# Running the edge pipeline of the EGAT kernel continuously across block boundaries, with finer interleaving of products, leaky steps and exponentials

A Trainium2 kernel in raw Bass, reviewed for correctness before it was run.

## The reference

~~~python
import numpy as np
import jax
import jax.numpy as jnp
def _softmax(x, axis=-1):
    return jax.nn.softmax(x, axis=axis)
def _gelu(x):
    return jax.nn.gelu(x, approximate=True)
def _silu(x):
    return jax.nn.silu(x)
def _sigmoid(x):
    return jax.nn.sigmoid(x)
def _layernorm(x, axis=-1, eps=1e-05):
    m = jnp.mean(x, axis=axis, keepdims=True)
    v = jnp.var(x, axis=axis, keepdims=True)
    return (x - m) / jnp.sqrt(v + eps)
def _scatter_add(tgt, idx, src, axis=0):
    return tgt.at[idx].add(src)
def _segment_sum(src, seg, n):
    return jax.ops.segment_sum(src, seg, n)
kernel_name = 'mk_gnn_preln_d1_gnn_r32_a4e86e'
def setup_inputs(seed: int=0):
    np.random.seed(seed)
    _w = jnp.asarray
    def _rec_inputs():
        import jax
        import jax.numpy as jnp
        _gk = jax.random.key(seed)
        x = -0.0005121 + 1.001 * jax.random.normal(jax.random.fold_in(_gk, 1), (3125, 32), jnp.float32)
        _s = jax.random.randint(jax.random.fold_in(_gk, 2), (50000,), 0, 3125, jnp.int32)
        _d = jax.random.randint(jax.random.fold_in(_gk, 3), (50000,), 0, 3125, jnp.int32)
        _loop = jnp.arange(3125, dtype=jnp.int32)
        src = jnp.concatenate([_s, _d, _loop])
        dst = jnp.concatenate([_d, _s, _loop])
        _o = jnp.argsort(dst, stable=True)
        src = src[_o]
        dst = dst[_o]
        edge_attr_32 = -5.3897e-05 + 0.999841 * jax.random.normal(jax.random.fold_in(_gk, 12), (103125, 32), jnp.float32)
        return (x, src, dst, edge_attr_32)
    x, src, dst, edge_attr_32 = _rec_inputs()
    def _L0_gnn_setup():
        import jax, jax.numpy as jnp
        import numpy as np
        N = 3125
        E = 25000
        H = 4
        D = 32
        NL = 3
        DN = 32
        DE = 32
        def _egat_layer(nf, ef, src, dst, W_ni, W_nj, W_fij, W_node, attn, bias):
            f_ni = nf @ W_ni
            f_nj = nf @ W_nj
            f_fij = ef @ W_fij
            f_out = f_ni[src] + f_nj[dst] + f_fij + bias
            f_out = jax.nn.leaky_relu(f_out, 0.2).reshape(-1, H, D)
            e = jnp.einsum('ehd,hd->eh', f_out, attn)
            emax = jax.ops.segment_max(e, dst, num_segments=N)
            a = jnp.exp(e - emax[dst])
            denom = jax.ops.segment_sum(a, dst, num_segments=N)
            a = a / denom[dst]
            h = (nf @ W_node).reshape(-1, H, D)
            m = h[src] * a[:, :, None]
            h_out = jax.ops.segment_sum(m, dst, num_segments=N)
            return (h_out, f_out)
        key = jax.random.key(seed)
        ks = jax.random.split(key, 10)
        s = 1.0 / np.sqrt(DN)
        inp = {'nf': jax.random.normal(ks[0], (N, DN), jnp.float32), 'ef': jax.random.normal(ks[1], (E, DE), jnp.float32), 'src': jax.random.randint(ks[2], (E,), 0, N, jnp.int32), 'dst': jax.random.randint(ks[3], (E,), 0, N, jnp.int32), 'W_ni': jax.random.normal(ks[4], (NL, DN, H * D), jnp.float32) * s, 'W_nj': jax.random.normal(ks[5], (NL, DN, H * D), jnp.float32) * s, 'W_fij': jax.random.normal(ks[6], (NL, DE, H * D), jnp.float32) * s, 'W_node': jax.random.normal(ks[7], (NL, DN, H * D), jnp.float32) * s, 'attn': jax.random.normal(ks[8], (NL, H, D), jnp.float32) * s, 'bias': jnp.zeros((NL, H * D), jnp.float32)}
        return inp
    _L0_gnn_all = _L0_gnn_setup()
    _L0_gnn_in = {k: v for k, v in _L0_gnn_all.items() if k in ('W_ni', 'W_nj', 'W_fij', 'W_node', 'attn', 'bias')}
    del _L0_gnn_all
    return {'x': x, 'src': src, 'dst': dst, 'edge_attr_32': edge_attr_32, 'L0_gnn_W_ni': _L0_gnn_in['W_ni'], 'L0_gnn_W_nj': _L0_gnn_in['W_nj'], 'L0_gnn_W_fij': _L0_gnn_in['W_fij'], 'L0_gnn_W_node': _L0_gnn_in['W_node'], 'L0_gnn_attn': _L0_gnn_in['attn'], 'L0_gnn_bias': _L0_gnn_in['bias']}
def reference(x, src, dst, edge_attr_32, L0_gnn_W_ni, L0_gnn_W_nj, L0_gnn_W_fij, L0_gnn_W_node, L0_gnn_attn, L0_gnn_bias):
    import jax
    import jax.numpy as jnp
    def _L0_gnn_ref(nf, ef, src, dst, W_ni, W_nj, W_fij, W_node, attn, bias):
        import jax, jax.numpy as jnp
        import numpy as np
        N = 3125
        E = 25000
        H = 4
        D = 32
        NL = 3
        DN = 32
        DE = 32
        def _egat_layer(nf, ef, src, dst, W_ni, W_nj, W_fij, W_node, attn, bias):
            f_ni = nf @ W_ni
            f_nj = nf @ W_nj
            f_fij = ef @ W_fij
            f_out = f_ni[src] + f_nj[dst] + f_fij + bias
            f_out = jax.nn.leaky_relu(f_out, 0.2).reshape(-1, H, D)
            e = jnp.einsum('ehd,hd->eh', f_out, attn)
            emax = jax.ops.segment_max(e, dst, num_segments=N)
            a = jnp.exp(e - emax[dst])
            denom = jax.ops.segment_sum(a, dst, num_segments=N)
            a = a / denom[dst]
            h = (nf @ W_node).reshape(-1, H, D)
            m = h[src] * a[:, :, None]
            h_out = jax.ops.segment_sum(m, dst, num_segments=N)
            return (h_out, f_out)
        for l in range(NL):
            nfh, efh = _egat_layer(nf, ef, src, dst, W_ni[l], W_nj[l], W_fij[l], W_node[l], attn[l], bias[l])
            nf = nfh.mean(axis=1)
            ef = efh.mean(axis=1)
        return nf
    h = jnp.maximum(_layernorm(x, axis=-1), 0.0)
    x = x + _L0_gnn_ref(h, edge_attr_32, src, dst, L0_gnn_W_ni, L0_gnn_W_nj, L0_gnn_W_fij, L0_gnn_W_node, L0_gnn_attn, L0_gnn_bias)
    return x
_drawn_inputs = setup_inputs
def setup_inputs(seed=0):
    import zlib
    import numpy as np
    out = dict(_drawn_inputs(seed))
    spreads = {'L0_gnn_bias': (0.0, 0.8)}
    factors = {'edge_attr_32': 8.0,
     'L0_gnn_W_ni': 8.0,
     'L0_gnn_W_nj': 8.0,
     'L0_gnn_W_fij': 8.0,
     'L0_gnn_attn': 8.0}
    for name, (base, spread) in spreads.items():
        noise = np.random.default_rng([zlib.crc32(name.encode()), seed]).standard_normal(out[name].shape)
        drawn = base * np.exp(spread * noise) if base else spread * noise
        out[name] = jnp.asarray(drawn.astype(out[name].dtype))
    for name, factor in factors.items():
        out[name] = (out[name] * factor).astype(out[name].dtype)
    return out
~~~

## The kernel before

This version passed the check below.

Parts that the change does not touch are left out, as marked.

~~~python
from contextlib import ExitStack
import concourse.bass as bass
from concourse import mybir
F32 = mybir.dt.float32
I32 = mybir.dt.int32
ALU = mybir.AluOpType
ACT = mybir.ActivationFunctionType
AX = mybir.AxisListType
P = 128
TB = 68
GT = 4
BIG = 1e38
FAR = float(1 << 20)
def egat_kernel(nc, x, src, dst, edge_attr, W_ni, W_nj, W_fij, W_node, attn, bias, out):
    N, D = x.shape
    E = src.shape[0]
    L, H, _ = attn.shape
    HD = H * D
    C = D + 1
    HC = H * C
    K = C + 2 * D
    DST0, EF0 = C, C + D
    NB = -(-E // (P * TB))
    NB += NB % 2
    T = NB * TB
    NP = NB // 2
    NG = TB // GT
    FULL = E // T
    REST = E - FULL * T
    NQ = 125
    NCOL = N // NQ
    M = H + D
    assert NQ * NCOL == N and TB % GT == 0 and HD == P and FULL < P and E < P * T
    SLOPE = 0.2
    PAD = P * T - E
    PADR = 98
    assert PAD * D % PADR == 0 and PAD * D // PADR <= TB * HC
    nf_tab = nc.dram_tensor("nf_tab", (N, C), F32, kind="Internal").ap()
    ef_tab = nc.dram_tensor("ef_tab", (P * T, D), F32, kind="Internal").ap()
    edge_first = nc.dram_tensor("edge_first", (P * T, D), F32, kind="Internal").ap()
    u_tab = nc.dram_tensor("u_tab", (P * T, HC), F32, kind="Internal").ap()
    m_tab = nc.dram_tensor("m_tab", (P * T, H), F32, kind="Internal").ap()
    dst_tab = nc.dram_tensor("dst_tab", (P, T), F32, kind="Internal").ap()
    run_tab = nc.dram_tensor("run_tab", (N + 1, 1), F32, kind="Internal").ap()
# ... lines 45 to 48 left out
    with ExitStack() as ctx:
        def sb(name, shape, dt=F32):
            return ctx.enter_context(nc.sbuf_tensor(name, shape, dt))
        def ps(name, shape):
            return ctx.enter_context(nc.psum_tensor(name, shape, F32))
        def sem(name):
            return ctx.enter_context(nc.semaphore(name))
# ... lines 56 to 60 left out
        U = [sb(f"U{s}", [P, TB * HC]) for s in range(2)]
# ... lines 62 to 147 left out
        ef_spread = sem("ef_spread")
        dst_spread = sem("dst_spread")
        turned = sem("turned")
        xT_ready = sem("xT_ready")
# ... lines 152 to 154 left out
        o_ready = sem("o_ready")
        sc_ready = sem("sc_ready")
        ef_out = [sem(f"ef_out{s}") for s in range(2)]
        max_done = sem("max_done")
        expo_done = sem("expo_done")
        wts_ready = sem("wts_ready")
        prod_done = sem("prod_done")
        sums_done = sem("sums_done")
        u_out = [sem(f"u_out{s}") for s in range(2)]
        sliced = sem("sliced")
        normed = sem("normed")
        m_wide = sem("m_wide")
        m_turned = sem("m_turned")
        end_in = sem("end_in")
        j = sem("j")
        j_exp1 = sem("j_exp1")
        jw_turned = sem("jw_turned")
        u_in_ready = sem("u_in_ready")
        j_exp2 = sem("j_exp2")
        u_fixed = sem("u_fixed")
        z_in = sem("z_in")
        nd = sem("nd")
        s_turned = sem("s_turned")
        sT_ready = sem("sT_ready")
        n_ready = sem("n_ready")
        x_out = sem("x_out")
        passed = {e: sem(f"passed_{e}") for e in ("sp", "pool", "pe")}
        EFI = (16, 32)
        UI = (32, 16)
        DB = NQ
        LEAKY_EVERY = 8
        part_groups = [NG // 4 + (a < NG % 4) for a in range(4)]
        part_of = [a for a in range(4) for _ in range(part_groups[a])]
        groups = [range(g, min(g + GT, NCOL)) for g in range(0, NCOL, GT)]
        JS, NS = 11, 4
        WI = 16 * (4 + 2 * H)
        with nc.Block() as block:
            @block.sync
            def _(eng):
                eng.wait_ge(zeroed, 3)
                eng.dma_start(dcol[0:FULL, 1:T + 1],
                              dst[0:FULL * T].rearrange("(p t) -> p t", t=T)).then_inc(dst_in, 16)
                eng.dma_start(dcol[FULL:FULL + 1, 1:REST + 1],
                              dst[FULL * T:E].rearrange("(p t) -> p t", p=1)).then_inc(dst_in, 16)
                eng.dma_start(dcol[1:FULL + 1, 0:1],
                              dst[T - 1:FULL * T].rearrange("(p t) -> p t", t=1)[::T, :]
                              , allow_slow_non_contiguous=True).then_inc(dst_in, 16)
                eng.dma_start(src_sb[0:FULL, :],
                              src[0:FULL * T].rearrange("(p t) -> p t", t=T)).then_inc(src_in, 16)
                eng.dma_start(src_sb[FULL:FULL + 1, 0:REST],
                              src[FULL * T:E].rearrange("(p t) -> p t", p=1)).then_inc(src_in, 16)
                eng.dma_start(x_sb[:, :],
                              x.rearrange("(q b) d -> q (b d)", b=NCOL)).then_inc(x_in, 16)
                eng.wait_ge(prep, 1)
                eng.dma_start(dst_tab[:, :], U[1][:, 1:T + 1]).then_inc(dst_out, 16)
                eng.dma_start(ef_tab[0:FULL * T, :].rearrange("(p t) d -> p (t d)", t=T),
                              edge_attr[0:FULL * T, :].rearrange("(p t) d -> p (t d)", t=T)
                              ).then_inc(ef_out[0], 16)
                eng.dma_start(ef_tab[FULL * T:E, :], edge_attr[FULL * T:E, :]
                              ).then_inc(ef_out[1], 16)
                eng.wait_ge(prep, 12)
                eng.dma_start(run_tab[0:N, :].rearrange("(q b) o -> q (b o)", b=NCOL),
# ... lines 217 to 228 left out
                eng.dma_start(ef_tab[E:P * T, :].rearrange("a d -> (a d)")
                              .rearrange("(r w) -> r w", r=PADR),
                              U[1][0:PADR, 0:PAD * D // PADR]).then_inc(ef_out[1], 16)
                eng.wait_ge(u_out[0], UI[0])
                eng.wait_ge(u_out[1], UI[1])
                eng.wait_ge(ef_out[1], EFI[1])
                eng.sem_inc(first_zero, 1)
                with eng.Fori(0, L, 1) as l:
                    eng.wait_ge(w_used, l + 1)
                    eng.wait_ge(o_ready, l * (NB * NG) + 2)
                    eng.sem_inc(passed["sp"], 1)
                    lw = bass.ds(l, 1)
                    def one(ap):
                        return ap.rearrange("a b c -> (a b) c")
                    eng.dma_start(w_edge[0:D, :], one(W_ni[lw, :, :])).then_inc(w_in, 16)
# ... lines 244 to 246 left out
                    for h in range(H):
                        eng.dma_start(w_out[h * D:(h + 1) * D, h:h + 1],
                                      attn[lw, h, :].rearrange("a d -> d a"),
                                      allow_slow_non_contiguous=True).then_inc(w_in, 16)
                        eng.dma_start(w_node[h * D:(h + 1) * D, :],
                                      one(W_node[lw, :, h * D:(h + 1) * D])).then_inc(w_in, 16)
                    eng.wait_ge(nf_ready, l + 1)
                    eng.dma_start(nf_tab.rearrange("(q b) c -> q (b c)", b=NCOL), nf[:, :]
                                  ).then_inc(tab_out, 16)
                    eng.wait_ge(ef_out[0], l * (16 * NP) + EFI[0])
                    eng.sem_inc(passed["sp"], 1)
                    eng.wait_ge(ef_out[1], l * (16 * NP) + EFI[1])
                    eng.wait_ge(first_out, l * (16 * NCOL) + 16 * NCOL)
                    eng.sem_inc(passed["sp"], 1)
                    def load(k, col):
                        eng.wait_ge(ef_spread, k)
                        eng.dma_start(ef_st[:, :], ef_blk[:, bass.ds(col, TB * D)]
                                      ).then_inc(ef_in, 16)
                        eng.wait_ge(dst_spread, k * D)
                        eng.dma_start(first_st[:, :], first_blk[:, bass.ds(col, TB * D)]
                                      ).then_inc(first_in, 16)
                    def store(k, b):
                        s = k[1]
                        eng.wait_ge(sums_done, k[0] * HC + (l + (HC + 1)))
# ... lines 271 to 286 left out
                eng.wait_ge(x_out, 16)
                eng.wait_ge(ef_out[0], EFI[0] + 16 * NP * L)
                eng.wait_ge(ef_out[1], EFI[1] + 16 * NP * L)
            @block.gpsimd
            def _(eng):
                eng.iota(jw[:, 0:P].bitcast(I32), pattern=[[1, P]], base=0, channel_multiplier=-1
                         ).then_inc(made, 1)
# ... lines 294 to 314 left out
                with eng.Fori(0, L, 1) as l:
# ... lines 316 to 329 left out
                    with eng.Fori(0, NP, 1) as i:
                        for s in range(2):
                            k = l * NB + i * 2 + s
                            eng.wait_ge(turned, k * NG + NG)
                            eng.wait_ge(prod_done, k + 1)
                            eng.tensor_copy(idx[s][:, :],
                                            src_sb[:, bass.ds((i * 2 + s) * TB, TB)]
# ... lines 337 to 339 left out
                            for t in range(TB):
                                eng.indirect_dma_start(rows[s][:, t * K:t * K + C], None,
# ... lines 342 to 344 left out
                                                       ).then_inc(
                                                           src_rows[s][part_of[t // GT]], 16)
                    eng.wait_ge(u_out[0], l * (32 * NP) + (UI[0] + 32 * NP))
                    eng.wait_ge(u_out[1], l * (32 * NP) + (UI[1] + 32 * NP))
                    eng.sem_inc(passed["pool"], 1)
                    eng.indirect_dma_start(u_end[:, :], None, u_tab[:, :],
                                           bass.IndirectOffsetOnAxis(ap=end_get[:, 0:1], axis=0)
                                           ).then_inc(end_in, 16)
                    eng.indirect_dma_start(m_end[:, :], None, m_tab[:, :],
                                           bass.IndirectOffsetOnAxis(ap=end_get[:, 0:1], axis=0)
                                           ).then_inc(end_in, 16)
                    eng.wait_ge(j, l * JS + JS)
                    eng.sem_inc(passed["pool"], 1)
                    eng.indirect_dma_start(u_tab[:, :],
                                           bass.IndirectOffsetOnAxis(ap=end_put[:, 0:1], axis=0),
                                           u_end[:, :], None,
                                           bounds_check=P * T - 1, oob_is_err=False
                                           ).then_inc(u_fixed, 16)
                    eng.wait_ge(u_fixed, l * 16 + 16)
                    eng.sem_inc(passed["pool"], 1)
                    for b in range(NCOL):
                        eng.indirect_dma_start(U[0][0:NQ, b * HC:(b + 1) * HC], None,
                                               u_tab[:, :],
                                               bass.IndirectOffsetOnAxis(
                                                   ap=last_idx[:, b:b + 1], axis=0)
                                               ).then_inc(z_in, 16)
            @block.tensor
            def _(eng):
                eng.wait_ge(prep, 3)
                eng.transpose(f_ps[0][:, 0:P], jwT[:, 0:P], ident[:, :]).then_inc(lasts_t, 1)
                eng.sem_inc(turned, 2 * NG)
                eng.sem_inc(f_ready, 2)
                eng.sem_inc(o_ready, 2)
                with eng.Fori(0, L, 1) as l:
                    eng.wait_ge(w_in, l * WI + WI)
                    eng.sem_inc(passed["pe"], 1)
                    def turn(k, i, s, g):
                        n, y = k * NG + g, (s * NG + g) % 2
                        a = part_of[g]
                        w = 16 * GT * part_groups[a]
                        if g == 0 or part_of[g - 1] != a:
                            eng.wait_ge(src_rows[s][a], (l * NP + i) * w + w)
                        eng.wait_ge(xT_ready, n + 1)
                        for u in range(GT):
                            t = g * GT + u
                            mm = eng.transpose(xT_ps[y][0:K, u * P:(u + 1) * P],
                                               rows3[s][:, t, :], ident[:, :])
                        mm.then_inc(turned, 1)
                    def edges(k, s, g):
                        n, y = k * NG + g, (s * NG + g) % 2
                        eng.wait_ge(xT_ready, n + 3)
                        eng.wait_ge(lr_ready, n + 1)
                        eng.matmul(f_ps[y][:, :], w_edge[:, :], xT[y][0:K, :],
                                   start=True, stop=True).then_inc(f_ready, 1)
                    def scores(k, s, g):
                        n, y = k * NG + g, (s * NG + g) % 2
                        eng.wait_ge(lr_ready, n + 3)
                        eng.wait_ge(sc_ready, n * 2 + 2)
                        for u in range(GT):
                            mm = eng.matmul(o_ps[y][:, u * M:(u + 1) * M],
                                            lr[y][:, u * P:(u + 1) * P], w_out[:, :],
                                            start=True, stop=True)
                        mm.then_inc(o_ready, 1)
                    with eng.Fori(0, NP, 1) as i:
                        for s in range(2):
                            k = l * NB + i * 2 + s
                            eng.wait_ge(dst_spread, k * D + 2 * D)
                            eng.wait_ge(ef_spread, k + 2)
                            for g in range(NG + 3):
                                if g < NG:
                                    turn(k, i, s, g)
                                if 1 <= g <= NG:
                                    edges(k, s, g - 1)
                                if g >= 3:
                                    scores(k, s, g - 3)
                    eng.wait_ge(m_wide, l * H + H)
                    for h in range(H):
                        mm = eng.transpose(f_ps[0][:, h * P:(h + 1) * P],
                                           m_spread[:, h * P:(h + 1) * P], ident[:, :])
                    mm.then_inc(m_turned, 1)
                    eng.wait_ge(j, l * JS + 4)
                    for h in range(H):
                        mm = eng.transpose(f_ps[1][:, h * P:(h + 1) * P],
                                           jw[:, h * P:(h + 1) * P], ident[:, :])
                    mm.then_inc(jw_turned, 1)
                    eng.wait_ge(j, l * JS + 5)
                    for h in range(H):
                        mm = eng.matmul(o_ps[0][:, h * C:(h + 1) * C],
                                        jwT[:, h * P:(h + 1) * P],
                                        U3[1][:, TB - 1, h * C:(h + 1) * C],
                                        start=True, stop=True)
                    mm.then_inc(u_in_ready, 1)
                    eng.wait_ge(nd, l * NS + 3)
                    def node_turn(n):
                        if n >= 2:
                            eng.wait_ge(sT_ready, l * len(groups) + (n - 1))
                        for u, b in enumerate(groups[n]):
                            mm = eng.transpose(xT_ps[n % 2][:, u * DB:(u + 1) * DB],
                                               U[1][0:NQ, b * HD:(b + 1) * HD],
                                               ident[0:NQ, 0:NQ])
                        mm.then_inc(s_turned, 1)
                    node_turn(0)
                    for n in range(len(groups)):
                        if n + 1 < len(groups):
                            node_turn(n + 1)
                        eng.wait_ge(sT_ready, l * len(groups) + (n + 1))
                        for u, b in enumerate(groups[n]):
                            mm = eng.matmul(n_ps[0:NQ, b * D:(b + 1) * D],
                                            xT[n % 2][:, u * DB:(u + 1) * DB], w_mean[:, :],
                                            start=True, stop=True)
                        mm.then_inc(n_ready, 1)
            @block.scalar
            def _(eng):
                eng.sem_inc(xT_ready, 2)
                eng.sem_inc(sc_ready, 4)
                eng.sem_inc(ef_spread, 1)
                eng.wait_ge(normed, 5)
                eng.activation(var, var, ACT.Sqrt).then_inc(rooted, 1)
                with eng.Fori(0, L, 1) as l:
                    def spread(k, s):
                        eng.wait_ge(ef_in, k * 16 + 16)
                        eng.wait_ge(turned, k * NG + NG)
                        eng.activation(rows3[s][:, :, EF0:K],
                                       ef_st[:, :].rearrange("p (t d) -> p t d", d=D),
                                       ACT.Copy).then_inc(ef_spread, 1)
                    def take_xT(k, s, g):
                        n, y = k * NG + g, (s * NG + g) % 2
                        eng.wait_ge(turned, n + 2 * NG + 1)
                        eng.wait_ge(f_ready, n + 1)
                        eng.activation(xT[y][0:K, :], xT_ps[y][0:K, :], ACT.Copy
                                       ).then_inc(xT_ready, 1)
                    def lower(k, s, g):
                        n, y = k * NG + g, (s * NG + g) % 2
                        eng.wait_ge(f_ready, n + 3)
                        eng.wait_ge(lr_ready, n + 1)
                        eng.activation(f_low[y][:, :], f_ps[y][:, :], ACT.Copy, scale=SLOPE
                                       ).then_inc(f_low_ready, 1)
                    def take_scores(k, s, g):
                        n, y = k * NG + g, (s * NG + g) % 2
                        eng.wait_ge(o_ready, n + 3)
                        o3 = o_ps[y][:, 0:GT * M].rearrange("p (t m) -> p t m", m=M)
                        eng.activation(sc[s][:, g * GT * H:(g + 1) * GT * H]
                                       .rearrange("p (t h) -> p t h", h=H),
                                       o3[:, :, 0:H], ACT.Copy).then_inc(sc_ready, 1)
                        eng.activation(ef_new[s][:, g * GT * D:(g + 1) * GT * D]
                                       .rearrange("p (t d) -> p t d", d=D),
                                       o3[:, :, H:M], ACT.Copy).then_inc(sc_ready, 1)
                    def block_steps(i, s, last):
                        k = l * NB + i * 2 + s
                        eng.wait_ge(prod_done, k + 1)
                        eng.wait_ge(ef_out[s], (l * NP + i) * 16 + EFI[s])
                        for g in range(NG + 3):
                            if g < NG:
                                take_xT(k, s, g)
                            if 1 <= g <= NG:
                                lower(k, s, g - 1)
                            if g >= 3:
                                take_scores(k, s, g - 3)
                        eng.wait_ge(sc_ready, k * (2 * NG) + (2 * NG + 4))
                        eng.dma_start(ef_blk[:, bass.ds((i * 2 + s) * (TB * D), TB * D)],
                                      ef_new[s][:, :]).then_inc(ef_out[s], 16)
                        if not last:
                            spread(k + 1, 1 - s)
                        eng.wait_ge(expo_done, k * 3 + 3)
                        eng.activation(wts[:, :, :], expo[:, :, :], ACT.Exp).then_inc(wts_ready, 1)
                    spread(l * NB, 0)
                    with eng.Fori(0, NP - 1, 1) as i:
                        for s in range(2):
                            block_steps(i, s, False)
                    block_steps(NP - 1, 0, False)
                    block_steps(NP - 1, 1, True)
                    eng.wait_ge(j, l * JS + 3)
                    eng.activation(jw[:, :], jw[:, :], ACT.Exp).then_inc(j_exp1, 1)
                    eng.wait_ge(j, l * JS + 8)
                    eng.activation(j_wts[:, :, :], j_exp[:, :, :], ACT.Exp).then_inc(j_exp2, 1)
                    for n in range(len(groups)):
                        w = len(groups[n]) * DB
                        eng.wait_ge(s_turned, l * len(groups) + (n + 1))
                        if n >= 2:
                            eng.wait_ge(n_ready, l * len(groups) + (n - 1))
                        eng.activation(xT[n % 2][:, 0:w], xT_ps[n % 2][:, 0:w], ACT.Copy
                                       ).then_inc(sT_ready, 1)
            @block.vector
            def _(eng):
                def wide(ap, shape):
                    return ap.broadcast_to(shape)
                eng.memset(dcol, N).then_inc(zeroed, 1)
                eng.memset(src_sb[:, :], 0).then_inc(zeroed, 1)
                eng.wait_ge(zeroed, 2)
                eng.memset(dcol[0:1, 0:1], -1).then_inc(zeroed, 1)
                eng.memset(u_end[:, :], float(E)).then_inc(zeroed, 1)
                eng.sem_inc(lr_ready, 2)
                eng.sem_inc(prod_done, 2)
                eng.sem_inc(dst_spread, D)
                eng.wait_ge(dst_in, 48)
                eng.tensor_copy(dcolf, dcol).then_inc(prep, 1)
                eng.wait_ge(made, 3)
                eng.tensor_scalar(ident[:, :], xmp, 0.0, None, ALU.is_equal).then_inc(prep, 1)
                eng.wait_ge(prep, 1)
                eng.tensor_copy(jwT[:, 0:P], wide(dcolf[:, T:T + 1], [P, P])).then_inc(prep, 1)
                eng.tensor_tensor(same[:, :], dcolf[:, 1:T + 1], dcolf[:, 0:T], ALU.is_equal
                                  ).then_inc(prep, 1)
                eng.wait_ge(prep, 4)
                eng.tensor_scalar(cut[:, :], same[:, :], -1.0, BIG, ALU.add, ALU.mult
                                  ).then_inc(prep, 1)
                eng.tensor_copy(node_f, first_idx[:, :]).then_inc(prep, 1)
# ... lines 551 to 591 left out
                eng.wait_ge(normed, 1)
                eng.tensor_scalar(mean, mean, 1.0 / D, None, ALU.mult).then_inc(normed, 1)
                eng.wait_ge(normed, 2)
                mean_w = wide(mean.rearrange("q (b o) -> q b o", o=1), wide_q)
                var_w = wide(var.rearrange("q (b o) -> q b o", o=1), wide_q)
                eng.tensor_tensor(xc, x3, mean_w, ALU.subtract).then_inc(normed, 1)
                eng.wait_ge(normed, 3)
                eng.tensor_tensor(xsq, xc, xc, ALU.mult).then_inc(normed, 1)
                eng.wait_ge(normed, 4)
                eng.tensor_reduce(var, xsq, AX.X, ALU.add).then_inc(prep, 1)
                eng.wait_ge(prep, 16)
                eng.tensor_scalar(var, var, 1.0 / D, 1e-5, ALU.mult, ALU.add).then_inc(normed, 1)
                eng.wait_ge(rooted, 1)
                eng.reciprocal(var, var).then_inc(normed, 1)
                eng.wait_ge(normed, 6)
                eng.tensor_tensor(xc, xc, var_w, ALU.mult).then_inc(normed, 1)
                eng.wait_ge(normed, 7)
                eng.memset(nf3[:, :, D:C], 1.0)
# ... lines 610 to 621 left out
                eng.scalar_tensor_tensor(last_idx[:, :], next_f, -1.0, has_edge[:, :],
                                         ALU.add, ALU.mult).then_inc(prep, 1)
                eng.tensor_scalar(part_f, has_edge[:, :], -FAR, FAR, ALU.mult, ALU.add
                                  ).then_inc(prep, 1)
# ... lines 626 to 635 left out
                eng.wait_ge(prep, 25)
                eng.tensor_tensor(m_end[:, 2:3], col, here, ALU.mult).then_inc(prep, 1)
                eng.tensor_scalar(m_end[:, 3:4], here, -FAR, FAR, ALU.mult, ALU.add
                                  ).then_inc(prep, 1)
# ... lines 640 to 646 left out
                with eng.Fori(0, L, 1) as l:
                    eng.wait_ge(w_in, l * WI + WI)
                    eng.tensor_scalar(w_mean[:, :], w_node[:, :], 1.0 / H, None, ALU.mult
                                      ).then_inc(w_used, 1)
                    eng.memset(U3[1][:, TB - 1, :], 0.0).then_inc(sums_done, 1)
                    eng.memset(mx3[1][:, TB, :], -BIG).then_inc(max_done, 1)
                    def slice_b(k, col, s):
                        eng.tensor_copy(same_b[s][:, :], same[:, bass.ds(col, TB)]
                                        ).then_inc(sliced, 1)
                        eng.tensor_copy(cut_b[s][:, :], cut[:, bass.ds(col, TB)]
                                        ).then_inc(sliced, 1)
                    def spread_dst(k, s, first):
                        eng.wait_ge(first_in, k * 16 + 16)
                        eng.wait_ge(turned, k * NG + NG)
                        eng.wait_ge(sliced, k * 2 + 2)
                        eng.wait_ge(dst_spread, k * D + D)
                        for d in range(D):
                            before = (nf_d1[:, d:d + 1] if first
                                      else rows3[1 - s][:, TB - 1, DST0 + d:DST0 + d + 1])
                            eng.tensor_tensor_scan(rows3[s][:, :, DST0 + d], same_b[s][:, :],
                                                   first3[:, :, d], before,
                                                   ALU.mult, ALU.add).then_inc(dst_spread, 1)
                    def leaky(k, s, g):
                        n, y = k * NG + g, (s * NG + g) % 2
                        eng.wait_ge(f_low_ready, n + 1)
                        eng.wait_ge(o_ready, n + 1)
                        eng.tensor_tensor(lr[y][:, :], f_ps[y][:, :], f_low[y][:, :], ALU.max
                                          ).then_inc(lr_ready, 1)
                    def recur(k, i, s, more, spread):
                        eng.wait_ge(sc_ready, k * (2 * NG) + (2 * NG + 4))
                        eng.wait_ge(u_out[s], (l * NP + i) * 32 + UI[s])
                        eng.wait_ge(max_done, k * (H + 1) + (l + 1))
                        eng.tensor_copy(mx3[s][:, 0, :], mx3[1 - s][:, TB, :]
                                        ).then_inc(max_done, 1)
                        for h in range(H):
                            eng.tensor_tensor_scan(mx3[s][:, 1:TB + 1, h], cut_b[s][:, :],
                                                   sc3[s][:, :, h], mx3[1 - s][:, TB, h:h + 1],
                                                   ALU.add, ALU.max).then_inc(max_done, 1)
                        eng.wait_ge(max_done, k * (H + 1) + (l + (H + 2)))
                        ex = [expo[:, a, :].rearrange("p (t h) -> p t h", h=H) for a in range(2)]
                        eng.tensor_tensor(ex[0], mx3[s][:, 0:TB, :], mx3[s][:, 1:TB + 1, :],
                                          ALU.subtract).then_inc(expo_done, 1)
                        eng.tensor_tensor(ex[1], sc3[s], mx3[s][:, 1:TB + 1, :],
                                          ALU.subtract).then_inc(expo_done, 1)
                        eng.wait_ge(expo_done, k * 3 + 2)
                        eng.tensor_tensor(ex[0], ex[0],
                                          wide(cut_b[s][:, :].rearrange("p (t o) -> p t o", o=1),
                                               [P, TB, H]), ALU.add).then_inc(expo_done, 1)
                        eng.wait_ge(wts_ready, k + 1)
                        full = [P, TB, H, C]
                        eng.tensor_tensor(
                            U[s][:, :].rearrange("p (t h c) -> p t h c", h=H, c=C),
                            wide(rows3[s][:, :, 0:C].rearrange("p t (o c) -> p t o c", o=1), full),
                            wide(wts[:, 1, :].rearrange("p (t h o) -> p t h o", h=H, o=1), full),
                            ALU.mult).then_inc(prod_done, 1)
                        eng.wait_ge(prod_done, k + 3)
                        eng.wait_ge(sums_done, k * HC + (l + 1))
                        decay = wts[:, 0, :].rearrange("p (t h) -> p t h", h=H)
                        g = 0
                        for c in range(HC):
                            eng.tensor_tensor_scan(U3[s][:, :, c], decay[:, :, c // C],
                                                   U3[s][:, :, c], U3[1 - s][:, TB - 1, c:c + 1],
                                                   ALU.mult, ALU.add).then_inc(sums_done, 1)
                            if more and c % LEAKY_EVERY == 0 and g < NG:
                                leaky(k + 1, 1 - s, g)
                                g += 1
                        if spread:
                            slice_b(k + 2, (i * 2 + (s + 2)) * TB, s)
                            spread_dst(k + 2, s, False)
                        while more and g < NG:
                            leaky(k + 1, 1 - s, g)
                            g += 1
                    eng.wait_ge(d1_in, l * 16 + 16)
                    for s in range(2):
                        slice_b(l * NB + s, s * TB, s)
                        spread_dst(l * NB + s, s, s == 0)
                    for g in range(NG):
                        leaky(l * NB, 0, g)
                    with eng.Fori(0, NP - 1, 1) as i:
                        for s in range(2):
                            recur(l * NB + i * 2 + s, i, s, True, True)
                    recur(l * NB + (NB - 2), NP - 1, 0, True, False)
                    recur(l * NB + (NB - 1), NP - 1, 1, False, False)
                    for h in range(H):
                        eng.tensor_copy(m_spread[:, h * P:(h + 1) * P],
                                        wide(mx3[1][:, TB, h:h + 1], [P, P])
                                        ).then_inc(m_wide, 1)
                    hpp = [P, H, P]
                    jw3 = jw[:, :].rearrange("p (h q) -> p h q", h=H)
                    eng.wait_ge(m_turned, l + 1)
                    eng.tensor_tensor(jw3, f_ps[0][:, :].rearrange("p (h q) -> p h q", h=H),
                                      wide(apart[:, :].rearrange("p (o q) -> p o q", o=1), hpp),
                                      ALU.add).then_inc(j, 1)
                    eng.wait_ge(j, l * JS + 1)
# ... lines 741 to 746 left out
                    eng.tensor_tensor(jw3, jw3,
                                      wide(joined[:, :].rearrange("p (o q) -> p o q", o=1), hpp),
                                      ALU.mult).then_inc(j, 1)
                    eng.wait_ge(jw_turned, l + 1)
                    eng.tensor_copy(jwT[:, :], f_ps[1][:, :]).then_inc(j, 1)
# ... lines 752 to 766 left out
                    eng.tensor_tensor(u_in3, o_ps[0][:, 0:HC].rearrange("p (h c) -> p h c", h=H),
                                      w_j[0], ALU.mult).then_inc(j, 1)
                    eng.tensor_tensor(u_end3, u_end3, w_j[1], ALU.mult).then_inc(j, 1)
                    eng.wait_ge(j, l * JS + 10)
                    eng.tensor_tensor(u_end[:, :], u_end[:, :], u_in[:, :], ALU.add
# ... lines 772 to 776 left out
                    eng.tensor_tensor(rden3, rden3,
                                      wide(has_edge[:, :].rearrange("q (b o) -> q b o", o=1),
                                           [NQ, NCOL, H]), ALU.mult).then_inc(nd, 1)
                    eng.wait_ge(nd, l * NS + 2)
                    eng.tensor_tensor(s4, z4[:, :, :, 0:D],
                                      wide(rden[:, :].rearrange("q (b h o) -> q b h o", h=H, o=1),
                                           [NQ, NCOL, H, D]), ALU.mult).then_inc(nd, 1)
                    eng.wait_ge(n_ready, l * len(groups) + len(groups))
                    bank = 2 * GT * P // 2 // D
# ... lines 786 to 794 left out
_INS = ['x', 'src', 'dst', 'edge_attr_32', 'L0_gnn_W_ni', 'L0_gnn_W_nj', 'L0_gnn_W_fij',
        'L0_gnn_W_node', 'L0_gnn_attn', 'L0_gnn_bias']
def kernel(**inputs):
# ... lines 798 to 803 left out
    for name in _INS:
        a = _np.ascontiguousarray(inputs[name])
        arrays[f"in_{name}_dram"] = a
        args.append(nc.dram_tensor(f"in_{name}_dram", a.shape, _mybir.dt.from_np(a.dtype),
                                   kind="ExternalInput").ap())
    args.append(nc.dram_tensor("out_0_dram", inputs['x'].shape, _mybir.dt.float32,
# ... lines 810 to 814 left out
~~~

## The change

The tensor and scalar engines used to finish all 17 groups of a block before starting the next, which drained the transpose, edge-matmul and score pipeline at each boundary. A shared `steps` helper now issues the three stages from one running group index, `AHEAD` = 3 groups ahead, so that a block's tail overlaps the next block's head. To keep the other engines in step, `weigh` and the edge-feature spread move into the score stage. The vector engine's large product is cut into four pieces with leaky steps between them, and the leaky spacing and gather parts are re-tuned.

~~~diff
--- before.py
+++ after.py
@@ -181,10 +181,16 @@
         passed = {e: sem(f"passed_{e}") for e in ("sp", "pool", "pe")}
         EFI = (16, 32)
         UI = (32, 16)
         DB = NQ
-        LEAKY_EVERY = 8
-        part_groups = [NG // 4 + (a < NG % 4) for a in range(4)]
+        LEAKY_EVERY = 10
+        AHEAD = 3
+        def steps(i, span, last, turn, edges, scores):
+            for jj in span:
+                for stage, m in ((turn, jj + AHEAD), (edges, jj + AHEAD - 1), (scores, jj)):
+                    if m >= 0 and not (last and m >= 2 * NG):
+                        stage(i + m // (2 * NG), m // NG % 2, m % NG)
+        part_groups = [NG // 4 + (a >= 4 - NG % 4) for a in range(4)]
         part_of = [a for a in range(4) for _ in range(part_groups[a])]
         groups = [range(g, min(g + GT, NCOL)) for g in range(0, NCOL, GT)]
         JS, NS = 11, 4
         WI = 16 * (4 + 2 * H)
@@ -377,47 +383,42 @@
                 eng.sem_inc(o_ready, 2)
                 with eng.Fori(0, L, 1) as l:
                     eng.wait_ge(w_in, l * WI + WI)
                     eng.sem_inc(passed["pe"], 1)
-                    def turn(k, i, s, g):
-                        n, y = k * NG + g, (s * NG + g) % 2
+                    def turn(i, s, g):
+                        n, y = (l * NB + i * 2 + s) * NG + g, (s * NG + g) % 2
+                        if g == 0:
+                            k = l * NB + i * 2 + s
+                            eng.wait_ge(dst_spread, k * D + 2 * D)
+                            eng.wait_ge(ef_spread, k + 2)
                         a = part_of[g]
                         w = 16 * GT * part_groups[a]
                         if g == 0 or part_of[g - 1] != a:
                             eng.wait_ge(src_rows[s][a], (l * NP + i) * w + w)
                         eng.wait_ge(xT_ready, n + 1)
                         for u in range(GT):
-                            t = g * GT + u
                             mm = eng.transpose(xT_ps[y][0:K, u * P:(u + 1) * P],
-                                               rows3[s][:, t, :], ident[:, :])
+                                               rows3[s][:, g * GT + u, :], ident[:, :])
                         mm.then_inc(turned, 1)
-                    def edges(k, s, g):
-                        n, y = k * NG + g, (s * NG + g) % 2
+                    def edges(i, s, g):
+                        n, y = (l * NB + i * 2 + s) * NG + g, (s * NG + g) % 2
                         eng.wait_ge(xT_ready, n + 3)
                         eng.wait_ge(lr_ready, n + 1)
                         eng.matmul(f_ps[y][:, :], w_edge[:, :], xT[y][0:K, :],
                                    start=True, stop=True).then_inc(f_ready, 1)
-                    def scores(k, s, g):
-                        n, y = k * NG + g, (s * NG + g) % 2
+                    def scores(i, s, g):
+                        n, y = (l * NB + i * 2 + s) * NG + g, (s * NG + g) % 2
                         eng.wait_ge(lr_ready, n + 3)
                         eng.wait_ge(sc_ready, n * 2 + 2)
                         for u in range(GT):
                             mm = eng.matmul(o_ps[y][:, u * M:(u + 1) * M],
                                             lr[y][:, u * P:(u + 1) * P], w_out[:, :],
                                             start=True, stop=True)
                         mm.then_inc(o_ready, 1)
-                    with eng.Fori(0, NP, 1) as i:
-                        for s in range(2):
-                            k = l * NB + i * 2 + s
-                            eng.wait_ge(dst_spread, k * D + 2 * D)
-                            eng.wait_ge(ef_spread, k + 2)
-                            for g in range(NG + 3):
-                                if g < NG:
-                                    turn(k, i, s, g)
-                                if 1 <= g <= NG:
-                                    edges(k, s, g - 1)
-                                if g >= 3:
-                                    scores(k, s, g - 3)
+                    steps(0, range(-AHEAD, 0), False, turn, edges, scores)
+                    with eng.Fori(0, NP - 1, 1) as i:
+                        steps(i, range(2 * NG), False, turn, edges, scores)
+                    steps(NP - 1, range(2 * NG), True, turn, edges, scores)
                     eng.wait_ge(m_wide, l * H + H)
                     for h in range(H):
                         mm = eng.transpose(f_ps[0][:, h * P:(h + 1) * P],
                                            m_spread[:, h * P:(h + 1) * P], ident[:, :])
@@ -466,54 +467,54 @@
                         eng.wait_ge(turned, k * NG + NG)
                         eng.activation(rows3[s][:, :, EF0:K],
                                        ef_st[:, :].rearrange("p (t d) -> p t d", d=D),
                                        ACT.Copy).then_inc(ef_spread, 1)
-                    def take_xT(k, s, g):
-                        n, y = k * NG + g, (s * NG + g) % 2
+                    def take_xT(i, s, g):
+                        n, y = (l * NB + i * 2 + s) * NG + g, (s * NG + g) % 2
                         eng.wait_ge(turned, n + 2 * NG + 1)
                         eng.wait_ge(f_ready, n + 1)
                         eng.activation(xT[y][0:K, :], xT_ps[y][0:K, :], ACT.Copy
                                        ).then_inc(xT_ready, 1)
-                    def lower(k, s, g):
-                        n, y = k * NG + g, (s * NG + g) % 2
+                    def lower(i, s, g):
+                        n, y = (l * NB + i * 2 + s) * NG + g, (s * NG + g) % 2
                         eng.wait_ge(f_ready, n + 3)
                         eng.wait_ge(lr_ready, n + 1)
                         eng.activation(f_low[y][:, :], f_ps[y][:, :], ACT.Copy, scale=SLOPE
                                        ).then_inc(f_low_ready, 1)
-                    def take_scores(k, s, g):
+                    def weigh(k):
+                        eng.wait_ge(expo_done, k * 3 + 3)
+                        eng.activation(wts[:, :, :], expo[:, :, :], ACT.Exp).then_inc(wts_ready, 1)
+                    def take_scores(i, s, g, first, last):
+                        k = l * NB + i * 2 + s
                         n, y = k * NG + g, (s * NG + g) % 2
+                        if g == 0:
+                            eng.wait_ge(prod_done, k + 1)
+                            eng.wait_ge(ef_out[s], (l * NP + i) * 16 + EFI[s])
                         eng.wait_ge(o_ready, n + 3)
                         o3 = o_ps[y][:, 0:GT * M].rearrange("p (t m) -> p t m", m=M)
                         eng.activation(sc[s][:, g * GT * H:(g + 1) * GT * H]
                                        .rearrange("p (t h) -> p t h", h=H),
                                        o3[:, :, 0:H], ACT.Copy).then_inc(sc_ready, 1)
                         eng.activation(ef_new[s][:, g * GT * D:(g + 1) * GT * D]
                                        .rearrange("p (t d) -> p t d", d=D),
                                        o3[:, :, H:M], ACT.Copy).then_inc(sc_ready, 1)
-                    def block_steps(i, s, last):
-                        k = l * NB + i * 2 + s
-                        eng.wait_ge(prod_done, k + 1)
-                        eng.wait_ge(ef_out[s], (l * NP + i) * 16 + EFI[s])
-                        for g in range(NG + 3):
-                            if g < NG:
-                                take_xT(k, s, g)
-                            if 1 <= g <= NG:
-                                lower(k, s, g - 1)
-                            if g >= 3:
-                                take_scores(k, s, g - 3)
-                        eng.wait_ge(sc_ready, k * (2 * NG) + (2 * NG + 4))
-                        eng.dma_start(ef_blk[:, bass.ds((i * 2 + s) * (TB * D), TB * D)],
-                                      ef_new[s][:, :]).then_inc(ef_out[s], 16)
-                        if not last:
+                        if g == 0 and not first:
+                            weigh(k - 1)
+                        if g == NG // 3 and not (last and s == 1):
                             spread(k + 1, 1 - s)
-                        eng.wait_ge(expo_done, k * 3 + 3)
-                        eng.activation(wts[:, :, :], expo[:, :, :], ACT.Exp).then_inc(wts_ready, 1)
+                        if g == NG - 1:
+                            eng.wait_ge(sc_ready, k * (2 * NG) + (2 * NG + 4))
+                            eng.dma_start(ef_blk[:, bass.ds((i * 2 + s) * (TB * D), TB * D)],
+                                          ef_new[s][:, :]).then_inc(ef_out[s], 16)
                     spread(l * NB, 0)
+                    steps(0, range(-AHEAD, NG), False, take_xT, lower,
+                          lambda i, s, g: take_scores(i, s, g, True, False))
                     with eng.Fori(0, NP - 1, 1) as i:
-                        for s in range(2):
-                            block_steps(i, s, False)
-                    block_steps(NP - 1, 0, False)
-                    block_steps(NP - 1, 1, True)
+                        steps(i, range(NG, 3 * NG), False, take_xT, lower,
+                              lambda i, s, g: take_scores(i, s, g, False, False))
+                    steps(NP - 1, range(NG, 2 * NG), True, take_xT, lower,
+                          lambda i, s, g: take_scores(i, s, g, False, True))
+                    weigh(l * NB + (NB - 1))
                     eng.wait_ge(j, l * JS + 3)
                     eng.activation(jw[:, :], jw[:, :], ACT.Exp).then_inc(j_exp1, 1)
                     eng.wait_ge(j, l * JS + 8)
                     eng.activation(j_wts[:, :, :], j_exp[:, :, :], ACT.Exp).then_inc(j_exp2, 1)
@@ -691,19 +692,31 @@
                         eng.wait_ge(expo_done, k * 3 + 2)
                         eng.tensor_tensor(ex[0], ex[0],
                                           wide(cut_b[s][:, :].rearrange("p (t o) -> p t o", o=1),
                                                [P, TB, H]), ALU.add).then_inc(expo_done, 1)
+                        g = 0
+                        if more:
+                            leaky(k + 1, 1 - s, g)
+                            g += 1
                         eng.wait_ge(wts_ready, k + 1)
-                        full = [P, TB, H, C]
-                        eng.tensor_tensor(
-                            U[s][:, :].rearrange("p (t h c) -> p t h c", h=H, c=C),
-                            wide(rows3[s][:, :, 0:C].rearrange("p t (o c) -> p t o c", o=1), full),
-                            wide(wts[:, 1, :].rearrange("p (t h o) -> p t h o", h=H, o=1), full),
-                            ALU.mult).then_inc(prod_done, 1)
+                        cut4 = [P, TB // GT, H, C]
+                        for a in range(GT):
+                            t = slice(a * (TB // GT), (a + 1) * (TB // GT))
+                            prod = eng.tensor_tensor(
+                                U3[s][:, t, :].rearrange("p t (h c) -> p t h c", c=C),
+                                wide(rows3[s][:, t, 0:C].rearrange("p t (o c) -> p t o c", o=1),
+                                     cut4),
+                                wide(wts[:, 1, t.start * H:t.stop * H]
+                                     .rearrange("p (t h o) -> p t h o", h=H, o=1), cut4),
+                                ALU.mult)
+                            if a == GT - 1:
+                                prod.then_inc(prod_done, 1)
+                            elif more:
+                                leaky(k + 1, 1 - s, g)
+                                g += 1
                         eng.wait_ge(prod_done, k + 3)
                         eng.wait_ge(sums_done, k * HC + (l + 1))
                         decay = wts[:, 0, :].rearrange("p (t h) -> p t h", h=H)
-                        g = 0
                         for c in range(HC):
                             eng.tensor_tensor_scan(U3[s][:, :, c], decay[:, :, c // C],
                                                    U3[s][:, :, c], U3[1 - s][:, TB - 1, c:c + 1],
                                                    ALU.mult, ALU.add).then_inc(sums_done, 1)
~~~

## The check

The check is the build for the chip, then a run in the instruction-level simulator with its race detector on. The run must end, and the outputs must be finite and agree with the reference within bounds. The ways it can end:

A. it passes
B. a data race: two accesses to the same memory (SBUF, PSUM or DRAM) that nothing orders, a PSUM bank conflict among them
C. a semaphore race: a wait that different increments can meet, or an increment or clear that is not ordered with a wait and can change what the wait sees
D. deadlock or hang: instructions wait on each other for ever, whether the build finds the cycle, the simulator stops, or the run times out
E. NaN or inf turns up in an output or on the way
F. wrong values: finite, but they differ from the reference by more than the check allows
G. a read of memory that was never written or still holds another tile's data, or an access out of bounds
H. the build refuses the kernel: no space, an operand or instruction that the hardware rules do not allow, or a check of the builder such as low-precision accumulation
I. the chip stops the program with an error

## The review, before the run

Sizes: TB = 68, GT = 4, NG = 17, NB = 12, NP = 6, D = 32, HC = 132. Group numbers below are the running index of layer 0, so block 1 is 17..33 and block 2 starts at 34.

**Trip coverage, safe.** The tensor engine runs jj = -3..-1, then five trips of 0..33, then a last 0..33 with m >= 34 dropped. The scalar engine runs -3..16, then five trips of 17..50, then 17..33. Each issues every stage 204 times per layer. `weigh` runs for blocks 0..10 at the next block's g = 0, and for block 11 after the loop. `spread` runs 12 times.

**PSUM and double buffers, safe.** NG is odd and NB even, so `y = (s * NG + g) % 2` follows the parity of n across blocks.
- `xT_ps`: `xT_ready >= n + 1`, offset 2, means copy n-2 is done.
- `f_ps` and `f_low`: `lr_ready >= n + 1` means leaky n-2 is done.
- `o_ps`: `sc_ready >= n * 2 + 2`, offset 4, means scores n-2 have been taken.
- `lr`: `o_ready >= n + 1` covers scores n-2.

**`sc`, `ef_new`, `wts`, safe.** The `prod_done` and `ef_out` waits moved to g == 0 of `take_scores`, before the first write. `wts` is still rewritten only after `expo_done` of its own block.

**Product split, safe.** The four slices of 17 steps cover TB. The last slice carries the increment on an in-order engine, so counts stay at one per block.

**Gather parts, safe.** `part_groups` becomes [4, 4, 4, 5]. The issuing side and the waiting side both read the same lists.

**Exponential handshake, safe.** `leaky(k + 1, 1 - s, 0)` precedes `wait_ge(wts_ready, k + 1)`. Score 17 can therefore be made and taken, and `weigh(0)` is reached.

**The boundary between blocks 1 and 2 deserves the least trust.** On the tensor engine, at jj = 31 of trip 0, `steps` issues `turn` for m = 34, then `edges` for m = 33, then `scores` for m = 31. Turn 34 is block 2 at g = 0, so it stops at `eng.wait_ge(dst_spread, k * D + 2 * D)` with k = 2, which is 128.

`dst_spread` starts at D = 32. The vector engine adds 32 each for blocks 0 and 1 before the leaky steps of block 0, giving 96. The missing 32 come from `spread_dst(k + 2, s, False)` inside `recur(0)`. That call stands after the whole `for c in range(HC)` loop.

Inside `recur(0)` the leaky steps of block 1 run as follows:
- g = 0 before the `wts` wait;
- g = 1..3 between the product slices;
- g = 4 at c = 0, g = 5 at c = 10, and so on up to g = 16 at c = 120.

Leaky g = 16 is n = 33 and waits for `f_low_ready >= 34`, which is `lower` of group 33. That waits for `f_ready >= 36`, which is `edges` of group 33. The tensor engine places that matmul behind turn 34.

The cycle is:
- turn 34 waits for `spread_dst(2)`;
- `spread_dst(2)` is queued behind leaky 33;
- leaky 33 waits for lower 33;
- lower 33 waits for edges 33;
- edges 33 is queued behind turn 34.

The scalar engine closes it a second way, because its `take_xT(34)` precedes `lower(33)`. The Trainium skill's "Trainium Architecture — The Big Picture" gives each engine its own instruction stream, joined only by semaphores. Its tensor-engine page lets only weight loads move ahead, so no matmul passes the blocked transpose.

Before the change, all of block 1's edges and scores preceded block 2's first transpose, so the late `spread_dst` was harmless. The first boundary (turn 17) still works because blocks 0 and 1 are both spread up front. The stall therefore comes in layer 0 during `recur(0)`, at c = 120. It does not depend on timing.

The sync engine's load/store order is not shown. The earlier `spread` at g = 5 could add a second cycle there, but the one above needs no hidden line. No unordered access was found before the stall.

Chances: A 2%, B 2%, C 1%, D 93%, E 0.5%, F 0.5%, G 0.5%, H 0.5%, I 0%.

Forecast: D

## The result

The version deadlocked.

~~~text
DeadlockException: Deadlock detected!
simulate(): machine quiescent with 5 timeline(s) still parked — deadlock:
  core 0 I-1788: parked on SemWait { wait: SyncWait { sync_type: semaphore, id: 135, ant_name: Some("dst_spread"), wait_mode: sem_ge_reg, wait_value: None, wait_reg: Some("PE_tmp_1784") }, receive_overhead_ns: 12 }
  core 0 I-3215: parked on SemWait { wait: SyncWait { sync_type: semaphore, id: 136, ant_name: Some("turned"), wait_mode: sem_ge_reg, wait_value: None, wait_reg: Some("Activation_tmp_3211") }, receive_overhead_ns: 4 }
  core 0 I-4431: parked on SemWait { wait: SyncWait { sync_type: semaphore, id: 139, ant_name: Some("f_low_ready"), wait_mode: sem_ge_reg, wait_value: None, wait_reg: Some("DVE_tmp_4428") }, receive_overhead_ns: 11 }
  core 0 I-5382: parked on SemWait { wait: SyncWait { sync_type: semaphore, id: 149, ant_name: Some("sums_done"), wait_mode: sem_ge_reg, wait_value: None, wait_reg: Some("SP_tmp_197") }, receive_overhead_ns: 0 }
  core 0 I-5395: parked on SemWait { wait: SyncWait { sync_type: semaphore, id: 148, ant_name: Some("prod_done"), wait_mode: sem_ge_reg, wait_value: None, wait_reg: Some("Pool_tmp_715") }, receive_overhead_ns: 8 }
  Core 0: DVE waits for ACT, ACT waits for PE, PE waits for DVE.
  The program has branches, so an instruction said to be still to come may never run.
  Core 0: DVE is stuck at I-4431 (EventSemaphore, just before kernel.py:674): f_low_ready (Sem139) is 33 and must be >= 34. ACT I-2716 (Activation, kernel.py:481) adds 1 on each pass of its loop, and ACT is stuck in that loop at I-3215; 67 more instructions would add to it.
  Core 0: ACT is stuck at I-3215 (RegisterAlu, just before kernel.py:475): turned (Sem136) is 68 and must be >= 69. PE I-1081 (Matmult, kernel.py:399) adds 1 on each pass of its loop, and PE is stuck in that loop at I-1788; 67 more instructions would add to it.
  Core 0: PE is stuck at I-1788 (RegisterAlu, just before kernel.py:399): dst_spread (Sem135) is 96 and must be >= 128. DVE I-3991 (TensorScalarPtr, kernel.py:667) adds 1 on each pass of its loop, and DVE is stuck in that loop at I-4431; 127 more instructions would add to it.
  Core 0: SP is stuck at I-5382 (FusedRegOps, just before kernel.py:277): sums_done (Sem149) is 122 and must be >= 133. DVE I-3960 (Memset, kernel.py:652) adds 1 on each pass of its loop, and DVE is stuck in that loop at I-4431; 528 more instructions would add to it.
  ... the rest is left out
~~~

## The repair

A later version passed the same check. Against the failing version:

~~~diff
--- before.py
+++ after.py
@@ -710,28 +710,29 @@
                                 ALU.mult)
                             if a == GT - 1:
                                 prod.then_inc(prod_done, 1)
                             elif more:
                                 leaky(k + 1, 1 - s, g)
                                 g += 1
                         eng.wait_ge(prod_done, k + 3)
                         eng.wait_ge(sums_done, k * HC + (l + 1))
                         decay = wts[:, 0, :].rearrange("p (t h) -> p t h", h=H)
+                        if spread:
+                            slice_b(k + 2, (i * 2 + (s + 2)) * TB, s)
                         for c in range(HC):
+                            if spread and c == HC // 3:
+                                spread_dst(k + 2, s, False)
                             eng.tensor_tensor_scan(U3[s][:, :, c], decay[:, :, c // C],
                                                    U3[s][:, :, c], U3[1 - s][:, TB - 1, c:c + 1],
                                                    ALU.mult, ALU.add).then_inc(sums_done, 1)
                             if more and c % LEAKY_EVERY == 0 and g < NG:
                                 leaky(k + 1, 1 - s, g)
                                 g += 1
-                        if spread:
-                            slice_b(k + 2, (i * 2 + (s + 2)) * TB, s)
-                            spread_dst(k + 2, s, False)
                         while more and g < NG:
                             leaky(k + 1, 1 - s, g)
                             g += 1
                     eng.wait_ge(d1_in, l * 16 + 16)
                     for s in range(2):
                         slice_b(l * NB + s, s * TB, s)
                         spread_dst(l * NB + s, s, s == 0)
                     for g in range(NG):
                         leaky(l * NB, 0, g)
~~~

## Which parts matter

Each of these was run through the same check:

- only the part of the repair at lines 719 to 720 (from `for c in range(HC):`) of the failing version: failed with a data race ("RaceCondition: Single-core race (core 0) / READ(same_b0) without proper synchronization with prior op WRITE(same_b0) which is DVE instruction #356, but this READ is only synchronized with DVE instructions through #322. / Prior Instruction I-4510 : DVE TensorCopy out=[dt.float32@same_b0_set:[[68, 128], [1, 68]]] in=[dt.float32@same_set:R[DVE_tmp_4254][[816, 128], [1, 68]]]  update:S[sliced]++1")
- only the part of the repair at lines 726 to 728 (from `if spread:`) of the failing version: deadlocked, as before

## Why

The fault is one of order: on the vector engine, block 2's destination spread is queued behind a leaky step that needs it. Group numbers below are the running index of layer 0, so block 1 is groups 17 to 33 and block 2 starts at 34.

**Tensor engine.** `steps` issues `turn` for jj + 3, then `edges` for jj + 2, then `scores` for jj. At jj = 31 it reaches turn 34 before edges 33. Turn 34 is g = 0 of block 2, so `eng.wait_ge(dst_spread, k * D + 2 * D)` asks for 128. The semaphore holds 32 from the start plus 32 each for blocks 0 and 1, which is the 96 in the message.

**Scalar engine.** In the same step it issues `take_xT(34)` before `lower(33)`. `take_xT(34)` needs `turned` >= 34 + 34 + 1 = 69. It finds 34 + 34 = 68. `lower(33)` stands behind it.

**Vector engine.** In `recur(0)`, leaky g = 0 comes before the `wts` wait, g = 1 to 3 between the product slices, and g = 4 to 16 at c = 0, 10, ..., 120. Leaky g = 16 is group 33 and needs `f_low_ready` >= 34. It finds 33. The missing `spread_dst(k + 2, s, False)` stands after the whole `for c in range(HC)` loop, so it is behind this wait.

`sums_done` confirms the place: one from the memset plus the scans c = 0 to 120 gives 122, the value printed for the sync engine's wait. The sync and Pool engines are stopped as a consequence. They are not in the ring that the tool names, which is DVE for ACT, ACT for PE, PE for DVE.

Before the change, all of block 1's edges and scores stood ahead of block 2's first transpose. The late spread then held back nothing that it waited for itself.

**The repair.** The hunk at 719 to 720 places `slice_b` ahead of the loop and `spread_dst` at c = HC // 3 = 44. Only leaky steps up to g = 8 (group 25) are issued before that. The spread's own `turned` wait is for 51, which is block 0's last transpose. `dst_spread` then reaches 128 without any work queued behind turn 34, and leaky 33 follows. This removes the cycle itself.

The part runs agree. Removing only the late call (726 to 728) still deadlocks, since block 2 is then never spread. Adding only the early call leaves both calls in place and fails with a race on `same_b0`. The second `slice_b` rewrites `same_b[0]`, but `sliced` already reached 6 through the first, so the second spread's wait passes at once.

The tool's numbers fit that reading. Leaky 33 orders the vector engine through leaky 31, issued at c = 100. After it come scans 101 to 131 and leaky 32 and 33, which is 33 instructions. The late `slice_b` copy is therefore the 34th, as #356 is to #322. That run thus got past the old stall; the deletion is needed because the second copy races and adds to `sliced` and `dst_spread` a second time.

The repaired version keeps `AHEAD`, `steps`, the sliced product, the moved `weigh`, the scalar engine's earlier `spread` and the new `part_groups`. None of these needed changing once the spread came early.

By the code, `LEAKY_EVERY = 11` would push leaky g = 16 into the trailing `while`, behind the late spread, and would also open this ring (not run). Whether c = 44 is better than other places before c = 120 is not settled.

## On a chip

The chip would hang as well, because the three waits depend only on code order and semaphore counts. This rests on the kernel's code and on the Trainium skill's "Debugging Trainium Hangs", which names an unsatisfiable set of semaphore waits as a cause of kernel hangs.

## The review in hindsight

The review forecast D and named the cycle the run showed. The deciding step was to list what stands ahead of what at the block 1 to 2 boundary: turn 34 before edges 33 on the tensor engine, and leaky 33 at c = 120 before `spread_dst` on the vector engine. Counting `dst_spread` as 96 against 128 closed it.

One detail of the run: the main list goes through "lower 33 waits for edges 33", which is a true dependency, but the scalar engine did not reach `lower(33)`. It stopped one instruction earlier, at `take_xT(34)`, with `turned` 68 against 69. The review gave that as "a second way". Both paths close the ring, and the order in `steps` decides that the scalar engine stops on this one.

The remark that the earlier `spread` at g = 5 "could add a second cycle" came to nothing. The scalar engine had passed it in both blocks before the stall, and the repaired version keeps it.

## What to carry to other kernels

When a software pipeline is made to run across a block boundary, the next block's first stage is issued ahead of the current block's last stages. An engine that produces an input of that first stage must then not queue that work behind a wait on those last stages. List, per engine and in code order, the instructions around the first boundary that has no up-front priming, and compare the semaphore values there. When a producer is moved, move it whole: a second copy of it adds counts, so count-based waits can be met early, which here gave a race.
